# A change to a kernel

A Trainium2 kernel in Tile for eight cores. Each change is traced through the code before it is run; then its result is given, and at the end why.

## The inputs

From the reference program:

~~~python
kernel_name = 'mk_adj_resnorm_d2_adj_r2_6a0649'
~~~

The reference program's inputs, by name, type and shape, before any split over the cores:

~~~text
x: bfloat16 [2048, 256]
adj: bfloat16 [2048, 2048]
L1_gnn_W_sa: bfloat16 [256, 256]
L1_gnn_a_sa: bfloat16 [1, 512]
L1_gnn_W_gcnb: bfloat16 [256, 256]
L1_gnn_b_gcnb: bfloat16 [256]
L1_gnn_Wa: bfloat16 [1, 512]
L1_gnn_ba: bfloat16 [1]
L1_gnn_Wb: bfloat16 [1, 512]
L1_gnn_bb: bfloat16 [1]
~~~

## The kernel

This version passes the check below.

~~~python
from concourse import bass, mybir
from concourse.libnrt import PhysicalAddress, get_dma_mask_from_physical, logical_to_physical_core_id
F32 = mybir.dt.float32
BF16 = mybir.dt.bfloat16
ALU = mybir.AluOpType
ACT = mybir.ActivationFunctionType
ENG = mybir.EngineType
PSUM = bass.MemoryType.PSUM
GROUPS = [list(range(8))]
BIG = 1e30
D = 256
def input_shard_spec():
    return {"adj": (("core_a", "core_b", "hbm"), None)}
def kernel(tc, ins, outs):
    nc = tc.nc
    x, adj = ins["x"], ins["adj"]
    W_sa, a_sa = ins["L1_gnn_W_sa"], ins["L1_gnn_a_sa"]
    W_g, b_g = ins["L1_gnn_W_gcnb"], ins["L1_gnn_b_gcnb"]
    Wa, ba, Wb, bb = ins["L1_gnn_Wa"], ins["L1_gnn_ba"], ins["L1_gnn_Wb"], ins["L1_gnn_bb"]
    out = outs[0]
    V, S, G, T = nc.vector, nc.scalar, nc.gpsimd, nc.tensor
    AX = mybir.AxisListType.X
    with tc.tile_pool(name="c", bufs=1) as cp, tc.tile_pool(name="w", bufs=2) as wp, tc.tile_pool(
        name="ps", bufs=1, space=PSUM
    ) as pp, tc.manual_schedule(engines={ENG.PE, ENG.DVE, ENG.Activation, ENG.SP, ENG.Pool}):
        a0c = [cp.tile([128, 512], BF16, name=f"a0c{c}") for c in range(4)]
        a1h = [cp.tile([128, 1024], BF16, name=f"a1h{c}") for c in range(2)]
        a_nat = [[a[:] for a in a0c], [a1h[c // 2][:, (c % 2) * 512 : (c % 2 + 1) * 512] for c in range(4)]]
        m_nat = [[cp.tile([128, 512], BF16, name=f"m_nat{t}{c}") for c in range(4)] for t in range(2)]
        x_sb = [cp.tile([128, 4, 257], BF16, name=f"x_sb{c}") for c in range(4)]
        x_loc = cp.tile([128, 2, D], BF16, name="x_loc")
        wsa = cp.tile([128, 2, D], BF16, name="wsa")
        wsaT = cp.tile([128, 2, D], BF16, name="wsaT")
        wg = cp.tile([128, 2, 258], BF16, name="wg")
        wr2 = cp.tile([128, 2, 2], BF16, name="wr2")
        bg_row = cp.tile([1, 258], BF16, name="bg_row")
        a_row = cp.tile([1, 512], BF16, name="a_row")
        a_rep = cp.tile([128, 4, 128], BF16, name="a_rep")
        ones_m = cp.tile([128, 128], BF16, name="ones_m")
        ident = cp.tile([128, 128], BF16, name="ident")
        eps = cp.tile([128, 2], F32, name="eps")
        NH = cp.tile([128, 1], F32, name="NH")
        warm = cp.tile([128, 512], BF16, name="warm")
        dummy = cp.tile([128, 1], F32, name="dummy")
        at = cp.tile([128, 16, 256], BF16, name="at")
        nt = cp.tile([128, 16, 256], BF16, name="nt")
        edge = cp.tile([128, 16, 256], BF16, name="edge")
        eraw = cp.tile([128, 4, 2, 256], BF16, name="eraw")
        sl_sb = cp.tile([128, 256], F32, name="sl_sb")
        et = cp.tile([128, 16, 256], BF16, name="et")
        x1p = [cp.tile([128, 258], BF16, name=f"x1p{t}") for t in range(2)]
        x1a = [cp.tile([128, 8, 130], BF16, name=f"x1a{t}") for t in range(2)]
        x1b = [cp.tile([128, 8, 128], BF16, name=f"x1b{t}") for t in range(2)]
        x1t = cp.tile([128, 2, 256], BF16, name="x1t")
        sr = [cp.tile([128, 8, 1], F32, name=f"sr{t}") for t in range(2)]
        nsr = [cp.tile([128, 8, 1], F32, name=f"nsr{t}") for t in range(2)]
        msr = [cp.tile([128, 8, 1], F32, name=f"msr{t}") for t in range(2)]
        csr = [cp.tile([128, 8, 1], F32, name=f"csr{t}") for t in range(2)]
        th = cp.tile([128, 2, 2], F32, name="th")
        sg = cp.tile([128, 2, 2], F32, name="sg")
        den = cp.tile([128, 2], F32, name="den")
        rden = cp.tile([128, 2], F32, name="rden")
        ca = cp.tile([128, 2], F32, name="ca")
        wl_rep = cp.tile([128, 2, 128], BF16, name="wl_rep")
        pe = cp.tile([128, 2], F32, name="pe")
        uA = cp.tile([128, 2, 256], BF16, name="uA")
        uE = cp.tile([128, 2, 256], BF16, name="uE")
        o_loc = [cp.tile([128, D], BF16, name=f"o_loc{t}") for t in range(2)]
        og = [cp.tile([128, 8, D], BF16, name=f"og{t}") for t in range(2)]
        V.memset(warm[:], 0.0)
        for c in range(4):
            V.memset(x_sb[c][:, :, 256:257], 1.0)
        V.memset(eps[:], 1e-5)
        V.memset(NH[:], -0.5)
        V.memset(og[1][:], 0.0)
        xv = x.rearrange("(c q p) d -> c p q d", p=128, q=4)
        def load_a0(eng, c):
            eng.dma_start(a_nat[0][c], adj[0:128, c * 512 : (c + 1) * 512])
        def load_a1(eng, c):
            eng.dma_start(a1h[c][:], adj[128:256, c * 1024 : (c + 1) * 1024])
        def load_x(eng, c):
            eng.dma_start(x_sb[c][:, :, 0:256], xv[c])
        load_a0(nc.sync, 0)
        load_a0(S, 2)
        load_a0(nc.sync, 1)
        load_a0(S, 3)
        S.activation(dummy[:], eps[:, 0:1], ACT.Sqrt)
        load_a1(nc.sync, 0)
        load_a1(nc.sync, 1)
        load_x(nc.sync, 0)
        load_x(nc.sync, 1)
        nc.sync.dma_start(wsa[:], W_sa.rearrange("(k p) d -> p k d", p=128))
        load_x(nc.sync, 2)
        load_x(nc.sync, 3)
        pid = nc.sync.partition_id()
        nc.sync.dma_start(x_loc[:], x[bass.ds(pid * 256, 256), :].rearrange("(t p) d -> p t d", t=2))
        G.dma_start(a_row[:], a_sa[:, :])
        G.memset(ident[:], 1.0)
        G.affine_select(
            out=ident[:], in_=ident[:], pattern=[[1, 128]], compare_op=ALU.is_equal, fill=0.0, base=0,
            channel_multiplier=-1,
        )
        G.memset(ones_m[:], 1.0)
        G.memset(og[0][:], 0.0)
        coll = tc.collective(
            replica_groups=GROUPS,
            shared_outs=[x1a[0][:], x1b[0][:], x1a[1][:], x1b[1][:], og[0][:], og[1][:]], sems=5,
        )
        cc = coll.__enter__()
        nc.sync.dma_start(wg[:, :, 0:256], W_g.rearrange("(k p) d -> p k d", p=128))
        with nc.allow_non_contiguous_dma(reason="tiny"):
            for n, W in ((0, Wa), (1, Wb)):
                wv = W.rearrange("o (h k p) -> (o p) h k", p=128, k=2)
                nc.sync.dma_start(wg[:, :, 256 + n], wv[:, 0, :])
                nc.sync.dma_start(wr2[:, :, n], wv[:, 1, :])
            nc.sync.dma_start(bg_row[:, 0:256], b_g.rearrange("(o n) -> o n", o=1))
            nc.sync.dma_start(bg_row[:, 256:257], ba.rearrange("(o n) -> o n", o=1))
            nc.sync.dma_start(bg_row[:, 257:258], bb.rearrange("(o n) -> o n", o=1))
        def bank(name, tag="tr", dt=F32):
            return pp.tile([128, 512], dt, name=name, tag=tag, bufs=5 if tag == "tr" else 1)
        def warmup(n, w):
            for _ in range(n):
                T.matmul(w, warm[:, 0:128], warm[:, 0 : w.shape[-1]], start=True, stop=True, skip_group_check=True)
        trs, trs_at = {}, {}
        def a_tr(t, g, tag="tr", eng=S):
            tr = bank(f"tr{t}{g}", tag)
            trs[t, g] = tr
            for q in range(4):
                T.matmul(
                    tr[:, q * 128 : (q + 1) * 128], a_nat[t][g][:, q * 128 : (q + 1) * 128], ident[:],
                    start=(q == 0), stop=(q == 3), skip_group_check=True,
                )
            js, sl = slice(4 * g, 4 * g + 4), slice(t * 128, (t + 1) * 128)
            trs_at[t, g] = lambda e: (e.copy if e is S else e.tensor_copy)(
                at[:, js, sl], tr[:].rearrange("p (q i) -> p q i", q=4)
            )
            if eng is not None:
                trs_at[t, g](eng)
        def m_tr(t, g, eng):
            tr = trs[t, g]
            for q in range(4):
                T.matmul(
                    tr[:, q * 128 : (q + 1) * 128], m_nat[t][g][:, q * 128 : (q + 1) * 128], dg[t][:],
                    start=False, stop=(q == 3), skip_group_check=True,
                )
            js, sl = slice(4 * g, 4 * g + 4), slice(t * 128, (t + 1) * 128)
            src = tr[:].rearrange("p (q i) -> p q i", q=4)
            if eng is S:
                S.copy(nt[:, js, sl], src)
            else:
                V.tensor_copy(nt[:, js, sl], src)
        def mm1(t, g):
            for q in range(4):
                j = 4 * g + q
                T.matmul(
                    acc[t][:, 0:257], nt[:, j, t * 128 : (t + 1) * 128], x_sb[g][:, q, :],
                    start=(j == 0), stop=(j == 15),
                )
        cn = [cp.tile([128, 4], F32, name=f"cn{t}") for t in range(2)]
        dg = [cp.tile([128, 128], BF16, name=f"dg{t}") for t in range(2)]
        rr = [cp.tile([128, 1], F32, name=f"rr{t}") for t in range(2)]
        def count(t, c):
            V.tensor_scalar(
                out=m_nat[t][c][:], in0=a_nat[t][c], scalar1=0.0, scalar2=0.0, op0=ALU.is_gt, op1=ALU.add,
                accum_out=cn[t][:, c : c + 1],
            )
        def ratio(t):
            cj = wp.tile([128, 4], F32, name="cj")
            cm = wp.tile([128, 1], F32, name="cm")
            V.tensor_scalar(
                out=cj[:], in0=cn[t][:], scalar1=2.5e-25, scalar2=0.0, op0=ALU.max, op1=ALU.add, accum_out=cm[:]
            )
            G.tensor_tensor(out=rr[t][:], in0=cm[:], in1=NH[:], op=ALU.pow)
        def diag(t):
            V.tensor_scalar(out=dg[t][:], in0=ident[:], scalar1=rr[t][:], scalar2=None, op0=ALU.mult)
        def big(t, g, eng=V):
            js, sl = slice(4 * g, 4 * g + 4), slice(t * 128, (t + 1) * 128)
            if g >= 2:
                eng.tensor_scalar(
                    out=edge[:, js, sl], in0=at[:, js, sl], scalar1=0.0, scalar2=None, op0=ALU.not_equal
                )
            else:
                eng.tensor_scalar(
                    out=edge[:, js, sl], in0=at[:, js, sl], scalar1=0.0, scalar2=BIG, op0=ALU.is_equal, op1=ALU.mult
                )
        def ln1(t, fill=()):
            fill = list(fill)
            w = wp.tile([128, D], F32, name="w")
            deg = acc[t][:, 256:257]
            V.scalar_tensor_tensor(
                out=w[:], in0=x_loc[:, t, :], scalar=deg, in1=acc[t][:, 0:256], op0=ALU.mult, op1=ALU.add
            )
            e2 = wp.tile([128, 1], F32, name="e2")
            V.tensor_scalar(out=e2[:], in0=deg, scalar1=deg, scalar2=1e-5, op0=ALU.mult, op1=ALU.mult)
            st = wp.tile([128, 6], F32, name="st")
            mv = wp.tile([128, 2], F32, name="mv")
            V.bn_stats(out=st[:], in_=w[:])
            if fill:
                fill.pop(0)()
            V.bn_aggr(out=mv[:], in_=st[:])
            sd = wp.tile([128, 1], F32, name="sd")
            S.activation(sd[:], mv[:, 1:2], ACT.Sqrt, bias=e2[:])
            dot = wp.tile([128, 1], F32, name="dot")
            junk = wp.tile([128, D], F32, name="junk")
            V.scalar_tensor_tensor(
                out=junk[:], in0=w[:], scalar=mv[:, 0:1], in1=mi[:, 0:256], op0=ALU.subtract, op1=ALU.mult,
                accum_out=dot[:],
            )
            rs = wp.tile([128, 1], F32, name="rs")
            V.reciprocal(rs[:], sd[:])
            V.tensor_scalar(out=x1p[t][:, 0:1], in0=dot[:], scalar1=rs[:], scalar2=None, op0=ALU.mult)
            V.tensor_scalar(
                out=x1p[t][:, 2:258], in0=w[:], scalar1=mv[:, 0:1], scalar2=rs[:], op0=ALU.subtract, op1=ALU.mult
            )
            V.scalar_tensor_tensor(
                out=x1p[t][:, 1:2], in0=dot[:], scalar=rs[:], in1=x1p[t][:, 0:1], op0=ALU.mult, op1=ALU.subtract
            )
        incs = {}
        def send(s, dst, src):
            incs[s] = incs.get(s, 0) + cc.remote_dma_broadcast_einops(
                dst, src, remote_sem=cc.sems[s], repeat="R p f -> S p R f"
            )
        def left_a(t):
            sl = slice(t * 128, (t + 1) * 128)
            tx = bank("tx", dt=BF16)
            for k in range(2):
                T.transpose(tx[:, k * 128 : (k + 1) * 128], x1p[t][:, 2 + k * 128 : 130 + k * 128], ident[:])
            (S.copy if t == 0 else V.tensor_copy)(x1t[:, :, sl], tx[:, 0:256].rearrange("p (k i) -> p k i", k=2))
        def left_b(t):
            for k in range(2):
                T.matmul(
                    mi[:, 256 + t * 128 : 384 + t * 128], wl_rep[:, k, :], x1t[:, k, t * 128 : (t + 1) * 128],
                    start=(k == 0), stop=(k == 1), skip_group_check=True,
                )
        wps = bank("wps", "acc0")
        warmup(4, wps[:])
        warmup(1, wps[:, 0:128])
        arp = bank("arp", "acc0")
        for g in (0, 2, 1, 3):
            a_tr(0, g)
            count(0, g)
        ratio(0)
        for b in range(4):
            T.matmul(
                arp[:, b * 128 : (b + 1) * 128], a_row[0:1, b * 128 : (b + 1) * 128], ones_m[0:1, :],
                start=(b == 0), stop=(b == 3), skip_group_check=True,
            )
        S.copy(a_rep[:], arp[:].rearrange("p (q i) -> p q i", q=4))
        count(1, 0)
        diag(0)
        big(0, 0, G)
        a_tr(1, 0, eng=None)
        a_tr(1, 1, "mi", eng=None)
        count(1, 1)
        count(1, 2)
        a_tr(1, 2, "acc1", eng=None)
        m_tr(0, 0, S)
        m_tr(0, 1, V)
        m_tr(0, 2, S)
        m_tr(0, 3, S)
        count(1, 3)
        ratio(1)
        big(0, 1, G)
        acc = [bank("acc0", "acc0"), None]
        mm1(0, 0)
        a_tr(1, 3, eng=None)
        trs_at[1, 0](V)
        trs_at[1, 1](V)
        trs_at[1, 2](S)
        mm1(0, 1)
        wtp = bank("wtp", "tr", BF16)
        for b in range(2):
            for k in range(2):
                T.transpose(
                    wtp[:, (2 * b + k) * 128 : (2 * b + k + 1) * 128], wsa[:, k, b * 128 : (b + 1) * 128], ident[:]
                )
        trs_at[1, 3](S)
        S.copy(wsaT[:], wtp[:].rearrange("p (b d) -> p b d", b=2))
        mm1(0, 2)
        diag(1)
        big(1, 0)
        big(1, 1)
        m_tr(1, 0, V)
        mm1(0, 3)
        m_tr(1, 1, S)
        m_tr(1, 2, S)
        m_tr(1, 3, S)
        big(1, 2)
        big(1, 3)
        acc[1] = bank("acc1", "acc1")
        mi = bank("mi", "mi")
        for b in range(2):
            T.matmul(mi[:, 0:256], a_rep[:, 2 + b, :], wsaT[:, b, :], start=(b == 0), stop=(b == 1))
        big(0, 2)
        ln1(0, [lambda: big(0, 3)])
        mm1(1, 0)
        mm1(1, 1)
        mm1(1, 2)
        mm1(1, 3)
        send(0, x1a[0][:], x1p[0][:, 0:130])
        send(1, x1b[0][:], x1p[0][:, 130:258])
        left_a(0)
        wlp = bank("wlp")
        for k in range(2):
            for b in range(2):
                T.matmul(
                    wlp[:, k * 128 : (k + 1) * 128], wsaT[:, b, k * 128 : (k + 1) * 128], a_rep[:, b, :],
                    start=(b == 0), stop=(b == 1),
                )
        S.copy(wl_rep[:], wlp[:, 0:256].rearrange("p (k d) -> p k d", k=2))
        UE = [bank("UE0"), bank("UE1")]
        fbs = [bank("fb0"), bank("fb1")]
        for t in range(2):
            T.matmul(fbs[t][:, 0:258], ones_m[0:1, :], bg_row[:], start=True, stop=False, skip_group_check=True)
        left_b(0)
        warmup(2, UE[0][:])
        UA = bank("UA", "acc0")
        def xs(t, r, k):
            return x1a[t][:, r, 2:130] if k == 0 else x1b[t][:, r, :]
        def mma(t, k, r):
            T.matmul(
                UA[:, k * 256 : (k + 1) * 256], xs(t, r, k), at[:, 2 * r + t, :],
                start=(t == 0 and r == 0 and k == 0), stop=(t == 1 and r == 7), skip_group_check=True,
            )
        def mme(t, h, r):
            for k in range(2):
                T.matmul(
                    UE[h][:, k * 128 : (k + 1) * 128], xs(t, r, k), et[:, 2 * r + t, h * 128 : (h + 1) * 128],
                    start=(t == 0 and r == FIRST and k == 0), stop=False, skip_group_check=True,
                )
        def mmr(t, h, r):
            T.matmul(
                slc[:, 2 + h : 3 + h], et[:, 2 * r + t, h * 128 : (h + 1) * 128], ones_m[:, 0:1], start=False,
                stop=False, skip_group_check=True,
            )
        FIRST = 0
        def escale(t):
            V.tensor_tensor(out=sr[t][:], in0=x1a[t][:, :, 0:1], in1=x1a[t][:, :, 1:2], op=ALU.add)
        def escale2(t):
            V.tensor_scalar(out=nsr[t][:], in0=sr[t][:], scalar1=-0.01, scalar2=None, op0=ALU.mult)
            V.tensor_scalar(out=msr[t][:], in0=sr[t][:], scalar1=-1.0, scalar2=None, op0=ALU.mult)
            V.tensor_scalar(out=csr[t][:], in0=sr[t][:], scalar1=1.0 / 0.99, scalar2=None, op0=ALU.mult)
        def escore(t, r):
            j = 2 * r + t
            sc = wp.tile([128, 256], F32, name="sc", bufs=4)
            V.scalar_tensor_tensor(
                out=sc[:], in0=mi[:, 256:512], scalar=sr[t][:, r, :], in1=edge[:, j, :], op0=ALU.add, op1=ALU.max
            )
            S.activation(et[:, j, :], sc[:], ACT.Exp, bias=nsr[t][:, r, :], scale=-0.99)
        def escore2(t, r):
            sc = wp.tile([128, 2, 256], F32, name="sc2", bufs=2)
            for q in range(2):
                V.tensor_scalar(
                    out=sc[:, q, :], in0=sl_sb[:], scalar1=msr[t][:, r + q, :], scalar2=csr[t][:, r + q, :],
                    op0=ALU.max, op1=ALU.add,
                )
            er = eraw[:, 2 * t + r // 2 - 2, :, :]
            S.activation(er, sc[:], ACT.Exp, scale=-0.99)
            js = slice(2 * r + t, 2 * r + t + 3, 2)
            G.tensor_tensor(out=et[:, js, :], in0=er, in1=edge[:, js, :], op=ALU.mult)
        cc.wait_inc(cc.sems[0], incs[0], acquire=[x1a[0][:]])
        cc.wait_inc(cc.sems[1], incs[1], acquire=[x1b[0][:]])
        for r in range(8):
            mma(0, 0, r)
        ln1(1)
        S.activation(dummy[:], eps[:, 0:1], ACT.Exp)
        send(2, x1a[1][:], x1p[1][:, 0:130])
        send(2, x1b[1][:], x1p[1][:, 130:258])
        cc.wait_inc(cc.sems[2], incs[2], acquire=[x1a[1][:], x1b[1][:]])
        left_a(1)
        escale(0)
        for r in range(3):
            mma(0, 1, r)
        left_b(1)
        for r in range(3, 8):
            mma(0, 1, r)
        escale2(0)
        S.copy(sl_sb[:], mi[:, 256:512])
        for r in range(4):
            escore(0, r)
        slc = bank("slc", "acc1")
        for t in range(2):
            for k in range(2):
                T.matmul(
                    slc[:, t : t + 1], x1t[:, k, t * 128 : (t + 1) * 128], wl_rep[:, k, 0:1],
                    start=(t == 0 and k == 0), stop=(k == 1), skip_group_check=True,
                )
        escale(1)
        escore2(0, 4)
        escale2(1)
        escore2(0, 6)
        S.activation(pe[:], slc[:, 0:2], ACT.Exp, scale=0.01)
        for t in range(2):
            for k in range(2):
                T.matmul(
                    fbs[t][:, 256:258], x1t[:, k, t * 128 : (t + 1) * 128], wr2[:, k, :], start=False, stop=False,
                    skip_group_check=True,
                )
        for r in range(2):
            for h in range(2):
                mme(0, h, r)
                mmr(0, h, r)
        for k in range(2):
            for r in range(8):
                mma(1, k, r)
        escore2(1, 4)
        S.copy(uA[:], UA[:].rearrange("p (k i) -> p k i", k=2))
        escore2(1, 6)
        for r in range(2, 8):
            for h in range(2):
                mme(0, h, r)
                mmr(0, h, r)
        escore(1, 0)
        escore(1, 1)
        t1s = []
        for t in range(2):
            sl = slice(t * 128, (t + 1) * 128)
            for k in range(2):
                T.matmul(
                    fbs[t][:, 0:258], uA[:, k, sl], wg[:, k, :], start=False, stop=(k == 1), skip_group_check=True
                )
            S.activation(th[:, t, :], fbs[t][:, 256:258], ACT.Tanh, scale=0.5)
        escore(1, 2)
        escore(1, 3)
        V.tensor_scalar(out=sg[:], in0=th[:], scalar1=0.5, scalar2=0.5, op0=ALU.mult, op1=ALU.add)
        for t in range(2):
            t1 = wp.tile([128, D], F32, name="t1")
            V.tensor_scalar(out=t1[:], in0=fbs[t][:, 0:256], scalar1=sg[:, t, 1:2], scalar2=None, op0=ALU.mult)
            t1s.append(t1)
        for r in (4, 5, 6, 7, 0, 1):
            for h in range(2):
                mme(1, h, r)
                mmr(1, h, r)
        mme(1, 0, 2)
        for r in (2, 3):
            for h in range(2):
                mmr(1, h, r)
        mme(1, 0, 3)
        mme(1, 1, 2)
        mme(1, 1, 3)
        fas, y2s, mvs, rss = [], [None, None], [None, None], [None, None]
        for t in range(2):
            sl = slice(t * 128, (t + 1) * 128)
            S.copy(uE[:, :, sl], UE[t][:, 0:256].rearrange("p (k i) -> p k i", k=2))
            fa = bank("fa")
            for k in range(2):
                T.matmul(fa[:, 0:256], uE[:, k, sl], wsa[:, k, :], start=(k == 0), stop=(k == 1))
            fas.append(fa)
        V.scalar_tensor_tensor(out=den[:], in0=pe[:], scalar=1e-5, in1=slc[:, 2:4], op0=ALU.mult, op1=ALU.add)
        V.reciprocal(rden[:], den[:])
        V.tensor_tensor(out=ca[:], in0=rden[:], in1=sg[:, :, 0], op=ALU.mult)
        def mix(t):
            t2 = wp.tile([128, D], F32, name="t2")
            V.scalar_tensor_tensor(
                out=t2[:], in0=fas[t][:, 0:256], scalar=ca[:, t : t + 1], in1=t1s[t][:], op0=ALU.mult, op1=ALU.add
            )
            t3 = wp.tile([128, D], F32, name="t3")
            S.activation(t3[:], t2[:], ACT.Tanh, scale=0.5)
            y2s[t] = t3
        def moments(t):
            y2 = wp.tile([128, D], F32, name="y2")
            V.scalar_tensor_tensor(
                out=y2[:], in0=y2s[t][:], scalar=0.5, in1=x1p[t][:, 2:258], op0=ALU.mult, op1=ALU.add
            )
            y2s[t] = y2
            st = wp.tile([128, 6], F32, name="st2")
            mv = wp.tile([128, 2], F32, name="mv2")
            V.bn_stats(out=st[:], in_=y2[:])
            V.bn_aggr(out=mv[:], in_=st[:])
            mvs[t] = mv
            rs = wp.tile([128, 1], F32, name="rs2")
            rss[t] = rs
            if t == 0:
                v = wp.tile([128, 1], F32, name="v2")
                V.tensor_scalar(out=v[:], in0=mv[:, 1:2], scalar1=1e-5, scalar2=None, op0=ALU.add)
                G.tensor_tensor(out=rs[:], in0=v[:], in1=NH[:], op=ALU.pow)
            else:
                sd = wp.tile([128, 1], F32, name="sd2")
                S.activation(sd[:], mv[:, 1:2], ACT.Sqrt, bias=eps[:, 0:1])
                V.reciprocal(rs[:], sd[:])
        def finish(t):
            V.tensor_scalar(
                out=o_loc[t][:], in0=y2s[t][:], scalar1=mvs[t][:, 0:1], scalar2=rss[t][:], op0=ALU.subtract,
                op1=ALU.mult,
            )
        mix(0)
        moments(0)
        mix(1)
        S.activation(dummy[:], eps[:, 0:1], ACT.Sqrt)
        finish(0)
        moments(1)
        finish(1)
        for arm in tc.SwitchCoreId([ENG.Pool]):
            me = arm.logical % 8
            dst = logical_to_physical_core_id(arm.logical - me, arm.node_id_4, trn_type="TRN2")
            pa = PhysicalAddress.from_phys(dst, node_id=arm.node_id_4)
            mask = get_dma_mask_from_physical(arm.pa.phys % 128, dst)
            for t in range(2):
                cc.remote_dma(
                    og[t][:, me, :], o_loc[t][:], remote_sem=cc.sems[3 + t], pid=pa.pnc, routing_id=pa.rid,
                    dma_engine_mask=mask,
                )
            if me == 0:
                total = 0
                for r in range(8):
                    src = logical_to_physical_core_id(arm.logical - me + r, arm.node_id_4, trn_type="TRN2")
                    total += bin(get_dma_mask_from_physical(src, dst)).count("1")
                for t in range(2):
                    cc.wait_inc(cc.sems[3 + t], total, acquire=[og[t][:]])
        coll.__exit__(None, None, None)
        ov = out.rearrange("(r t p) d -> t p r d", p=128, t=2)
        for t in range(2):
            nc.sync.dma_start(ov[t], og[t][:])
~~~

## The check

Each version is built for the chip and then run in the instruction-level simulator with its race detector on. The run must end, and the outputs must be finite and agree with the reference within bounds. A version can fail by a data race, a semaphore race, a deadlock, NaN or inf, wrong values, a read of memory that it has not written, or a refusal by the build. The simulator fills memory that was never written with NaN and refuses most reads of bytes that still belong to an earlier tile. Tile gives a tile its slot at its first write; tiles of one tag take their slots in the order in which the code first writes them, while other ready work may be reordered; a deadlock over slots is found when the kernel is built.

## Change 1, to the kernel above

~~~diff
--- before.py
+++ after.py
@@ -267,6 +267,7 @@
         trs_at[1, 0](V)
         trs_at[1, 1](V)
         trs_at[1, 2](S)
+        big(1, 0, G)
         mm1(0, 1)
         wtp = bank("wtp", "tr", BF16)
         for b in range(2):
@@ -278,21 +279,21 @@
         S.copy(wsaT[:], wtp[:].rearrange("p (b d) -> p b d", b=2))
         mm1(0, 2)
         diag(1)
-        big(1, 0)
-        big(1, 1)
+        big(0, 2)
+        big(0, 3)
+        big(1, 2)
         m_tr(1, 0, V)
-        mm1(0, 3)
         m_tr(1, 1, S)
         m_tr(1, 2, S)
+        mm1(0, 3)
         m_tr(1, 3, S)
-        big(1, 2)
+        big(1, 1)
         big(1, 3)
         acc[1] = bank("acc1", "acc1")
         mi = bank("mi", "mi")
         for b in range(2):
             T.matmul(mi[:, 0:256], a_rep[:, 2 + b, :], wsaT[:, b, :], start=(b == 0), stop=(b == 1))
-        big(0, 2)
-        ln1(0, [lambda: big(0, 3)])
+        ln1(0)
         mm1(1, 0)
         mm1(1, 1)
         mm1(1, 2)
@@ -376,8 +377,6 @@
             mma(0, 1, r)
         escale2(0)
         S.copy(sl_sb[:], mi[:, 256:512])
-        for r in range(4):
-            escore(0, r)
         slc = bank("slc", "acc1")
         for t in range(2):
             for k in range(2):
@@ -385,11 +384,14 @@
                     slc[:, t : t + 1], x1t[:, k, t * 128 : (t + 1) * 128], wl_rep[:, k, 0:1],
                     start=(t == 0 and k == 0), stop=(k == 1), skip_group_check=True,
                 )
+        escore(0, 0)
+        S.activation(pe[:], slc[:, 0:2], ACT.Exp, scale=0.01)
+        for r in range(1, 4):
+            escore(0, r)
         escale(1)
         escore2(0, 4)
         escale2(1)
         escore2(0, 6)
-        S.activation(pe[:], slc[:, 0:2], ACT.Exp, scale=0.01)
         for t in range(2):
             for k in range(2):
                 T.matmul(
~~~

### Trace

1. The diff, hunk by hunk.
 - Hunk 1 adds `big(1, 0, G)` after the three `trs_at[1, *]` copies. It reads `at[:, 0:4, 128:256]` and writes `edge[:, 0:4, 128:256]` on Pool.
 - Hunk 2 removes V's `big(1, 0)`. After `diag(1)` it puts `big(0, 2)`, `big(0, 3)` and `big(1, 2)`. `mm1(0, 3)` moves behind `m_tr(1, 2, S)`, and `big(1, 1)` moves behind `m_tr(1, 3, S)`. `ln1(0)` loses its fill. Banks: acc0, acc1, mi, tr.
 - Hunk 3 removes the four `escore(0, r)` from in front of `slc`.
 - Hunk 4 puts them after the `slc` matmuls, with `pe` between r=0 and r=1.
 - Hunk 5 removes the old `pe` line.

2. Is every part of `edge` still written once, before its readers? The calls are (0,0)G, (0,1)G, (1,0)G, (0,2)V, (0,3)V, (1,2)V, (1,1)V and (1,3)V: all eight (t,g) pairs, none twice. `escore(0,0)` reads `edge[:,0,:]`, from (0,0) and (1,0). `escore(1,3)` reads j=7, from (0,1) and (1,1). `escore2(1,6)` reads j=13 and 15, from (0,3) and (1,3). Each write is emitted before the first read, so Tile orders Pool's write against V's read.

3. Does `big(1, 0, G)` read written data, and is it legal? `trs_at[1, 0](V)` writes `at[:, 0:4, 128:256]` two lines earlier. Both operands are bf16 in SBUF, so the Trainium skill's rule that GpSimd cannot access PSUM is not touched. With g=0 it takes the `is_equal`, `mult` by BIG form, the same operation as `big(0, 0, G)`, so the values are those V would give. Its Pool neighbour in front is `big(0, 1, G)`, which writes other bytes (j 4..7, columns 0..127).

4. Could Pool block something V needs, closing a cycle? Pool order: `ratio(0)` pow, `big(0,0)`, `ratio(1)` pow, `big(0,1)`, `big(1,0)`. `diag(1)` needs the `ratio(1)` pow, which stands in front of the new line. `big(1,0)` needs V's `trs_at[1,0]`, which stands before `diag(1)` and needs only PE's `a_tr(1,0)`. No edge runs back.

5. Do the moved V `big` calls wait on something behind them? `big(0,2)` and `big(0,3)` need S copies from `a_tr(0,2)` and `a_tr(0,3)`. `big(1,2)` needs `trs_at[1, 2](S)`, emitted before `wtp`. S reaches it after the `m_tr(0,*)` copies, which need PE work and `dg[0]` only. `m_tr(1, 0, V)` needs `dg[1]`, written by V before. `big(1,1)` needs V's `trs_at[1,1]`. All inputs lie earlier.

6. Does the later `mm1(0, 3)` disturb a bank or a slot? PE now runs `m_tr(1,0)`, `m_tr(1,1)`, `m_tr(1,2)`, then j=12..15 into acc0, then `m_tr(1,3)`. Those transposes accumulate in tr, mi and acc1 slots with start=False. None touches acc0, so no `first_mm` clears the open group's bits there; j=15 still stops it before `ln1(0)` reads. `mm1(0,3)` reads `nt[:, 12:16, 0:128]`, copied by S in `m_tr(0,3,S)`.

7. Slots: tag tr still goes tr00, tr02, tr01, tr03, tr10, tr13, wtp, then tx. No allocation moved. `acc[1]` first writes in `mm1(1,0)`, after tr12's last reader, `m_tr(1,2,S)`. `mi` follows `m_tr(1,1,S)`. tr10's last reader is V's copy, which is reachable by step 5.

8. Does `ln1(0)` without fill lose a wait? `fill=()` skips the pop; `bn_aggr` directly follows `bn_stats` on V through `st`. The Trainium skill warns that VectorE's drain does not make such a read safe without a semaphore. Here Tile tracks the read-after-write on `st` and emits the wait, since no critical section surrounds it.

9. Does `pe` read `slc` when it is ready? The first matmul, t=0, k=0, has start=True and clears the bank's bits. Column 1's k=0 overwrites and k=1 adds, and all four precede `pe` in the code. The `mmr` writes to columns 2 and 3 come later, with start=False on clear bits; Tile serializes them against ScalarE's same-bank read.

10. Can S hang at `pe`? `slc` takes acc1 once `ln1(1)` has read `acc[1]` on V, before any escore. The matmuls need `x1t` from both `left_a` calls and `wl_rep`, all earlier. PE's preceding `mma(0,1,r)` and `left_b(1)` need no later S result. `escore(0,0)` needs `mi`, `sr[0]` and `nsr[0]`, set by `escale(0)` and `escale2(0)`. The four `sc` tiles fit bufs=4. `pe` is read only by `den`, much later.

11. Semaphore waits and sends are unmoved. The riskiest new access is Pool's read of `at[:, 0:4, 128:256]`, closed by `trs_at[1, 0](V)` emitted before it. No fault was found, so the forecast is a pass.

Verdict before the run: it passes the check (chance of passing: 93 in 100).

### Result

The version passed the check.

## Why change 1 passed

A near version read memory that it had not written, or went out of bounds:

~~~text
concourse.bass_interp.WorkerFailure: Worker process crashed during simulation: 1 (exit code 1), 2 (exit code 1), 3 (exit code 1), 4 (exit code 1), 5 (exit code 1), 6 (exit code 1), 7 (exit code 1), 8 (exit code 1)
Worker 1 raised RuntimeError: Attempt to read data for sbuf tensor at_137 (id: 38) accessed memory that's uninitialized
(The other workers' errors are in this exception's `raised`, and on stderr.)
~~~

From that version to this one:

~~~diff
--- before.py
+++ after.py
@@ -262,5 +262,4 @@
         ratio(1)
         big(0, 1, G)
-        big(1, 0, G)
         acc = [bank("acc0", "acc0"), None]
         mm1(0, 0)
@@ -269,4 +268,5 @@
         trs_at[1, 1](V)
         trs_at[1, 2](S)
+        big(1, 0, G)
         mm1(0, 1)
         wtp = bank("wtp", "tr", BF16)
~~~

The riskiest place is Pool's new read in `big(1, 0, G)`: `at[:, 0:4, 128:256]`. Row tile 1's four transposes are issued with `eng=None`, so `a_tr` only stores the copy into `at` in `trs_at`; nothing writes that slice until `trs_at[1, 0](V)`. In this version that line stands three lines above the new call, so Tile records a read after a write across V and Pool and makes Pool wait.

The near version called `big(1, 0, G)` directly after `big(0, 1, G)`, ahead of `trs_at[1, 0](V)`. Tile derives dependencies from the order in which the code records accesses. A read recorded before the write gets no wait on it; instead the later write must wait for the read. Pool therefore read bytes nobody had written, and all eight workers crashed; worker 1 names `at_137` as uninitialized. The message names the tensor, not the instruction, but the only line that differs is this call.

The deciding rule comes from the code's order and the language's dependency tracking, and the message confirms it. The other moved calls keep it too: `big(0, 2)` and `big(0, 3)` follow the copies inside `a_tr(0, g)`, `big(1, 2)` follows `trs_at[1, 2](S)`, and `big(1, 1)` follows `trs_at[1, 1](V)`. `big(1, 3)`, which did not move, still follows `trs_at[1, 3](S)`.

On a chip. No chip run of this version is shown, and a pass in the simulator leaves that open.

The trace in hindsight. The forecast was right. Step 3 decided it: it found `trs_at[1, 0](V)` ahead of the Pool read and named the slice it writes. Step 11 named that same access as the riskiest, which the near version's crash bears out.

Step 3 is false in "two lines earlier": `trs_at[1, 1](V)` and `trs_at[1, 2](S)` stand between, so it is three lines earlier. Step 1 is false in "Hunk 5": the diff has four hunks, and the old `pe` line is removed in the fourth.

The pass settles, for the simulator, the doubts of steps 4, 5, 7 and 10 about a cycle over Pool, V, S or slots, and step 9's read of `slc`. No step rested on left-out lines.

To carry over. When an elementwise call that reads a tile is moved to another engine or earlier in the code, find the line that actually writes the slice it reads, including copies deferred through a stored lambda, and check that this line is recorded before the call.
